# A change to a kernel

A Trainium2 kernel in raw Bass. Each change is traced through the code before it is run; then its result is given, and at the end why.

## The inputs

The reference program's inputs, by name, type and shape:

~~~text
x: float32 [128, 128, 512]
adj: bool [128, 128, 128]
L0_gnn_map_w: float32 [512, 512]
L0_gnn_map_b: float32 [512]
L0_gnn_q_w: float32 [512, 512]
L0_gnn_q_b: float32 [512]
L0_gnn_k_w: float32 [512, 512]
L0_gnn_k_b: float32 [512]
L0_gnn_gcn_map_w: float32 [512, 512]
L0_gnn_gcn_map_b: float32 [512]
L0_gnn_gcn_W: float32 [64, 64]
L1_gnn_Wq: float32 [512, 256]
L1_gnn_Wk: float32 [512, 256]
L1_gnn_Wv: float32 [512, 256]
L1_gnn_Wo: float32 [256, 512]
L1_gnn_bo: float32 [512]
~~~

## The kernel

This version passes the check below. Parts that the changes do not touch are left out, as marked.

~~~python
import math
from contextlib import ExitStack
import concourse.bass as bass
from concourse import mybir
F32 = mybir.dt.float32
U32 = mybir.dt.uint32
BF16 = mybir.dt.bfloat16
F16 = mybir.dt.float16
U8 = mybir.dt.uint8
ALU = mybir.AluOpType
ACT = mybir.ActivationFunctionType
AX_X = mybir.AxisListType.X
AX_XY = mybir.AxisListType.XY
RED = bass.bass_isa.ReduceOp
P = 128
# ... lines 16 to 18 left out
M, M_OUT, V, V_OUT, Q, K, LQ, LK, WO, LV, LV_OUT = range(11)
SCALED = 11
# ... lines 21 to 37 left out
BANKS = 4
# ... lines 39 to 47 left out
        self.bank, self.before, self.full, self.last = bank, before, full, last
# ... lines 49 to 51 left out
    units, used, last, full = {}, [0] * BANKS, [None] * BANKS, 0
    for place, (u, what, there) in enumerate(order):
        bank = place % BANKS
# ... lines 55 to 76 left out
    def unit(self, name, back=0):
        return self.units[self.n - back, name]
# ... lines 79 to 94 left out
def build(nc, x, adj, map_w, map_b, q_w, q_b, k_w, k_b, gcn_map_w, gcn_map_b, gcn_W, Wq, Wk, Wv, Wo, bo, out):
    B, S, D = x.shape
# ... lines 97 to 99 left out
    C = D // P
    INNER = Wq.shape[1]
    DH = 64
    H1 = INNER // DH
    C1 = INNER // P
    SCALE = float(DK) ** -0.5
# ... lines 106 to 108 left out
    with ExitStack() as ctx:
        def sb(name, shape, dt=F32):
            return ctx.enter_context(nc.sbuf_tensor(name, shape, dt))
        def sem(name):
            return ctx.enter_context(nc.semaphore(name))
        w_m = [sb(f"w_m_{s}", [P, C, D], F16) for s in ("hi", "lo")]
        w_q = [sb(f"w_q_{s}", [P, C, D], F16) for s in ("hi", "lo")]
        w_k = [sb(f"w_k_{s}", [P, C, D], F16) for s in ("hi", "lo")]
        w_v = [sb(f"w_v_{s}", [P, C, D], F16) for s in ("hi", "lo")]
# ... lines 118 to 130 left out
        scale = sb("scale", [P, SCALED])
# ... lines 132 to 146 left out
        bias_v = sb("bias_v", [P, D])
# ... lines 148 to 159 left out
        h_t = sb("h_t", [P, 2, 2, 2, C, P], F16)
# ... lines 161 to 224 left out
        s_ps = ctx.enter_context(nc.psum_tensor("s_ps", [P, 2, 4, P], F32))
        c_ps = ctx.enter_context(nc.psum_tensor("c_ps", [P, 2, 4 * P], F32))
        unit_ps = ctx.enter_context(nc.psum_tensor("unit_ps", [P, BANKS, 4 * P], F32))
        def av(a):
            return s_ps[:, a].rearrange("p b n -> p (b n)")[:, 0:4 * (DK + 1)].rearrange("p (h d) -> p h d", h=4)
        def head_at(place):
            return place % 4 * 2 + place // 4
# ... lines 232 to 237 left out
        cols_in = sem("cols_in")
        map_b_in = sem("map_b_in")
        bo_in = sem("bo_in")
        consts = sem("consts")
        ones_in = sem("ones_in")
# ... lines 243 to 248 stand in the diff
        x_in = [sem(f"x_in{i}") for i in range(2)]
        a_in = [sem(f"a_in{i}") for i in range(4)]
        xres_in = [sem(f"xres_in{i}") for i in range(2)]
        h_in = sem("h_in")
# ... lines 253 to 258 left out
        unit_full = sem("unit_full")
        unit_out = [sem(f"unit_out{i}") for i in range(BANKS)]
        s_full = sem("s_full")
# ... lines 262 to 278 left out
        masked = sem("masked")
# ... lines 280 to 294 left out
        q_lo = sem("q_lo")
# ... lines 296 to 321 left out
        st_q = e_ec[:, :, :, :].rearrange("p a h n -> p (a h n)").rearrange("p (c n) -> p c n", c=C)
        st_k = h1_t[:, :, :, :, :, :].rearrange("p g a s c n -> p (g a s c n)").bitcast(F32).rearrange("p (c n) -> p c n", c=C)
        st_gcn = qk_hl[:, :, :, :, :].rearrange("p a s c n -> p (a s c n)").bitcast(F32).rearrange("p (c n) -> p c n", c=C)
        st_l = [(h1_sb[:, :, :], Wo, w_o, WO),
                (x1[:, 4:6, :].rearrange("p a (c n) -> p (a c) n", c=2), Wq, w_lq, LQ),
# ... lines 327 to 347 stand in the diff
            def load_columns(dst, src, loaded):
                for c in range(C):
                    cols = slice(c * P, (c + 1) * P)
                    sp.dma_start(dst[:, :, cols], src[:, cols].rearrange("(c p) n -> p c n", p=P)).then_inc(loaded[c], 16)
            def load_column(dst, src):
                sp.dma_start(dst[:, :], src.rearrange("(c p) -> p c", p=P), allow_slow_non_contiguous=True).then_inc(cols_in, 16)
            def load_first_weights():
                for dst, src in ((col_map_b, map_b), (col_gb, gcn_map_b)):
                    sp.dma_start(dst[:, :], src.rearrange("(c p) -> p c", p=P),
                                 allow_slow_non_contiguous=True).then_inc(map_b_in, 16)
                sp.wait_ge(consts, 1)
# ... lines 359 to 366 stand in the diff
                for dst, src, _, _ in st_l:
                    sp.dma_start(dst, src.rearrange("(c p) n -> p c n", p=P)).then_inc(l_in, 16)
                sp.dma_start(bias_o[:, :], bo.rearrange("(a n) -> a n", a=1).broadcast_to([P, D])).then_inc(bo_in, 16)
            def turn_o1(s):
                if s.has(-5):
                    sp.wait_ge(o1_lo, s.at(lambda t: t - 5 + 1))
                    settle(sp, settled_sp, s.i)
                    if s.has(-7):
                        sp.wait_ge(unit_full, s.unit("wo", back=2).full)
# ... lines 376 to 379 left out
            def turn_h1(s):
                if s.has(-2):
# ... lines 382 to 384 left out
                    if s.has(-4 - back):
                        sp.wait_ge(unit_full, s.unit("lv", back=back).full)
# ... lines 387 to 389 left out
            def turn_p1(s, behind):
                if s.has(-behind):
                    sp.wait_ge(p1_lo, s.at(lambda t: t - behind + 1))
                    settle(sp, settled_sp, s.i)
                    if s.has(-behind - 2):
                        sp.wait_ge(unit_full, s.unit("o1e" if behind == 4 else "o1o", back=1).full)
# ... lines 396 to 399 left out
            def turn_e(s, part, ready):
                if s.has(0):
# ... lines 402 to 405 left out
                    sp.dma_start_transpose(ec_of(s)[:, part], e_hl_of(s)[:, part].rearrange("p h n -> p (h n)")).then_inc(
                        et_last if s.n == B - 1 else et_in, 16)
            def load_adj(s):
                if s.has(3):
                    wait(sp, blocked1, s.at(lambda t: t))
                    settle(sp, settled_sp, s.i)
                    wait(sp, ec_done, s.at(lambda t: t))
                    settle(sp, settled_sp, s.i)
                    sp.dma_start(adj_in[:, (s.n + 3) % 4, :], adj[s.graph(3)]).then_inc(a_in[(s.n + 3) % 4], 16)
# ... lines 415 to 419 left out
            def store(s):
                if s.has(-5):
                    u = s.unit("wo")
                    sp.wait_ge(unit_out[u.bank], u.before + 1)
                    settle(sp, settled_sp, s.i)
                    sp.dma_start(out[s.graph(-5)], ybuf[:, s.n % 2, :]).then_inc(y_out[s.n % 2], 16)
            def turn_x(s):
                for a in range(2):
                    if s.has(3 + a):
                        sp.wait_ge(h_lo, s.at(lambda t: t + 3 + a + 1))
                        settle(sp, settled_sp, s.i)
                        if s.has(0):
                            sp.wait_ge(unit_full, s.unit("vb", back=3).full)
                        settle(sp, settled_sp, s.i)
                        sp.dma_start_transpose(h_t[:, (s.n + 3) // 2 % 2, a].rearrange("p s c n -> p (s c) n"),
                                               h_hl[:, a].rearrange("p s n -> p (s n)")).then_inc(h_in, 16)
# ... lines 436 to 442 left out
            def slot(s):
                if s.odd:
                    turn_h1(s)
                    load_adj(s)
# ... lines 447 to 453 left out
                else:
                    turn_o1(s)
                    turn_h1(s)
                    load_adj(s)
# ... lines 458 to 463 left out
            load_x(Slot(-5, None, B))
            load_columns(st_map, map_w, map_in)
# ... lines 466 to 474 stand in the diff
            a, b, c, d, e, f, g = late_slots(B)
            turn_o1(a)
# ... lines 477 to 508 left out
        def _(pool):
# ... lines 510 to 559 left out
            def e_lower(s):
                if s.has(0):
                    pool.wait_ge(e_hi, s.at(lambda t: t + 1))
                    nc.gpsimd.tensor_tensor(e_hl[:, 1], e_sb[:, :, :], e_hl[:, 0], ALU.subtract).then_inc(e_lo, 1)
            def v_lower(s):
                for a in range(2):
                    if s.has(a):
                        pool.wait_ge(v_hi, s.at(lambda t: t + a + 1))
                        nc.gpsimd.tensor_tensor(v_sb[:, 1, (s.n + a) % 4, :, 0:DK],
                                                v_rows_sb[:, a, :].rearrange("p (h d) -> p h d", h=H),
                                                v_sb[:, 0, (s.n + a) % 4, :, 0:DK], ALU.subtract).then_inc(v_lo, 1)
# ... lines 571 to 616 left out
            def m_lower(s):
                if s.has(2):
                    b = (s.n + 2) // 2 % 2
                    pool.wait_ge(m_hi, s.at(lambda t: (t + 2) // 2 + 1))
                    nc.gpsimd.tensor_tensor(m_hl[:, b, 1], m_sb[:, :, :], m_hl[:, b, 0], ALU.subtract).then_inc(m_lo, 1)
            def norm_l1(s):
                if s.has(-1):
                    before = s.at(lambda t: 4 * (t - 1))
# ... lines 625 to 629 left out
                    pool.wait_ge(ln1_step, before + 2)
                    nc.gpsimd.tensor_tensor(rstd1[:, :], ve1[:, :], minus_half[:, 0:1], ALU.pow).then_inc(ln1_step, 1)
                    pool.wait_ge(ln1_step, before + 3)
                    nc.gpsimd.tensor_tensor(shift1[:, :], nm1[:, :], rstd1[:, :], ALU.mult).then_inc(ln1_step, 1)
            def norm_l0(s):
                if s.has(4):
                    before = s.at(lambda t: 4 * ((t + 4) // 2))
# ... lines 637 to 641 left out
                    pool.wait_ge(ln0_step, before + 2)
                    nc.gpsimd.tensor_tensor(rstd0[:, :], ve0[:, :], minus_half[:, 0:2], ALU.pow).then_inc(ln0_step, 1)
                    pool.wait_ge(ln0_step, before + 3)
                    nc.gpsimd.tensor_tensor(shift0[:, :], nm0[:, :], rstd0[:, :], ALU.mult).then_inc(ln0_step, 1)
            def slot(s):
                if s.odd:
                    h1_lower(s)
                    squares_last(s)
                    keep_and_block(s)
# ... lines 651 to 654 left out
                    q_lower(s, 1)
                    e_lower(s)
# ... lines 657 to 662 stand in the diff
                    keep_and_block(s)
                    result_base(s)
                    p1_lower(s, 4)
                    e_lower(s)
                    m_lower(s)
                    p1_lower(s, 3)
                    norm_l1(s)
                    norm_l0(s)
            norm_l0(Slot(-4, None, B))
# ... lines 672 to 675 left out
            early, before_0 = Slot(-2, None, B), Slot(-1, None, B)
            norm_l0(early)
            m_lower(early)
            squares_last(before_0)
            x_lower(before_0)
            pool.wait_ge(scale_done, 2)
            keep_and_block(before_0)
            q_lower(before_0, 0)
            norm_rows(before_0)
            q_lower(before_0, 1)
# ... lines 686 to 689 left out
            v_lower(a)
            norm_l1(a)
            h1_lower(b)
            keep_and_block(a)
# ... lines 694 to 718 left out
        def _(act):
# ... lines 720 to 727 left out
            def scores_exp(s):
                if s.has(0):
                    wait(act, den_done, s.at(lambda t: t - 1))
                    act.wait_ge(mx_done, s.at(lambda t: t + 1))
                    nc.scalar.activation(neg_mx[:, :], mx[:, :], ACT.Copy, bias=LOG_EXP_SCALE, scale=-SCALE).then_inc(neg_mx_done, 1)
                    act.wait_ge(neg_mx_done, s.at(lambda t: t + 1))
                    exp_rows(e_of(s), neg_mx[:, :], H, e_done, row_sum[:, s.n % 2, :])
# ... lines 735 to 744 left out
            def e_upper(s):
                if s.has(0):
                    act.wait_ge(ec_done, s.at(lambda t: t + 1))
                    if not s.late or s.n == B - 2:
                        wait(act, et_in, s.at(lambda t: 32 * t))
                    nc.scalar.activation(e_hl_of(s)[:, 0], e_of(s)[:, :, :], ACT.Copy).then_inc(e_hi, 1)
            def v_upper(s, name, ahead):
                if s.has(ahead):
                    u = s.unit(name)
                    act.wait_ge(unit_out[u.bank], u.before + 1)
                    wait(act, av_full, s.at(lambda t: t + ahead - 3))
                    nc.scalar.activation(v_sb[:, 0, (s.n + ahead) % 4, :, 0:DK],
                                         v_rows_sb[:, s.n % 2 + ahead - 2, :].rearrange("p (h d) -> p h d", h=H),
                                         ACT.Copy).then_inc(v_hi, 1)
# ... lines 759 to 792 left out
            def o1_upper(s, behind):
                if s.has(-behind):
# ... lines 795 to 798 left out
                    nc.scalar.activation(o_hl[:, b, 0, :], o1_sb[:, b, :], ACT.Copy).then_inc(o1_hi, 1)
            def qk_upper(s, name, src, dst, half, done):
                if s.has(1):
                    u = s.unit(f"{name}{2 * half}{2 * half + 1}")
                    act.wait_ge(unit_out[u.bank], u.before + 1)
                    wait(act, s_full, s.at(lambda t: t + 1))
                    c = slice(2 * half, 2 * half + 2)
                    nc.scalar.activation(dst[:, 0, c, :], src[:, c, :], ACT.Copy).then_inc(done, 1)
            def squares(s):
                if s.has(2):
                    u = s.unit("m23")
                    act.wait_ge(unit_out[u.bank], u.before + 1)
                    if s.has(0):
                        act.wait_ge(unit_full, s.unit("norm", back=1).full)
                    nc.scalar.activation(sq_t[:, :, :], m_sb[:, :, :], ACT.Square).then_inc(squared, 1)
            def m_upper(s):
                if s.has(2):
                    b = (s.n + 2) // 2 % 2
                    u = s.unit("m23")
                    act.wait_ge(unit_out[u.bank], u.before + 1)
                    wait(act, c_full, s.at(lambda t: t))
                    nc.scalar.activation(m_hl[:, b, 0], m_sb[:, :, :], ACT.Copy).then_inc(m_hi, 1)
            def lqk_upper(s, name, dst, k):
                if s.has(-3):
                    u = s.unit(name)
                    act.wait_ge(unit_full, u.full)
                    if s.has(-5):
                        act.wait_ge(unit_full, s.unit("s1b", back=1).full)
                    nc.scalar.activation(dst[:, 0].rearrange("p c n -> p (c n)"), unit_ps[:, u.bank, :], ACT.Copy,
                                         scale=unscale[:, k:k + 1]).then_inc(lqk_hi, 1)
            def slot(s):
                if s.odd:
                    x_rows(s)
                    scores_exp(s)
# ... lines 833 to 835 left out
                    e_upper(s)
                    o1_upper(s, 4)
                    qk_upper(s, "k", k_sb, k_hl, 0, k_hi)
                    lqk_upper(s, "lq", lq_hl, LQ)
                    qk_upper(s, "k", k_sb, k_hl, 1, k_hi)
# ... lines 841 to 846 stand in the diff
                    e_upper(s)
# ... lines 848 to 855 stand in the diff
                    h1_upper(s)
                    v_upper(s, "vb", 3)
            def split_upper(kind, dst, c, k, scaled):
                ps, _, _, full = prep_at(kind, c)
                act.wait_ge(scale_done, scaled)
                act.wait_ge(prep_full, full)
# ... lines 862 to 871 stand in the diff
                act.wait_ge(x_in[a], 16)
                nc.scalar.activation(xa[:, a, :], xa[:, a, :], ACT.Relu, bias=shift0[:, a:a + 1],
                                     scale=rstd0[:, a:a + 1]).then_inc(h_done, 1)
                act.wait_ge(h_done, a + 1)
                nc.scalar.activation(h_hl[:, a, 0, :], xa[:, a, :], ACT.Copy).then_inc(h_hi, 1)
            for c in range(C):
                split_upper("turn_m", w_m, c, M, 1)
# ... lines 879 to 907 stand in the diff
            over_slots(act, B, slot)
            a, b, c, d, e, f, g = late_slots(B)
            scores_exp(a)
            h1_rows(a)
            h1_upper(a)
            e_upper(a)
            lv_upper(a)
            scores_exp(b)
            e_upper(b)
# ... lines 917 to 939 left out
        def _(dve):
            def scores_mask(s):
                if s.has(0):
# ... lines 943 to 945 left out
                    nc.vector.scalar_tensor_tensor(
                        out=e_of(s), in0=adj_in[:, s.n % 4, :].unsqueeze(1).broadcast_to([P, H, P]),
                        scalar=-BLOCKED, in1=s_ps[:, :, :, :].rearrange("p a b n -> p (a b) n"), op0=ALU.mult,
                        op1=ALU.add).then_inc(masked, 1)
# ... lines 950 to 953 left out
            def gate(s):
                if s.has(0):
                    dve.wait_ge(e_done, s.at(lambda t: t + 1))
                    dve.wait_ge(c_full, s.at(lambda t: t + 1))
                    nc.vector.scalar_tensor_tensor(
                        out=e_of(s), in0=c_ps[:, :, :].rearrange("p a (b n) -> p (a b) n", b=4),
                        scalar=0.0, in1=e_of(s), op0=ALU.is_gt,
                        op1=ALU.mult).then_inc(ec_done, 1)
            def e_lower(s):
                if s.has(0):
                    dve.wait_ge(e_hi, s.at(lambda t: t + 1))
                    nc.vector.tensor_tensor(e_hl_of(s)[:, 1], e_of(s), e_hl_of(s)[:, 0], ALU.subtract).then_inc(e_lo, 1)
# ... lines 966 to 992 left out
            def m_features(s, half):
                if s.has(2):
                    wait(dve, m_lo, s.at(lambda t: (t + 2) // 2))
                    wait(dve, squared, s.at(lambda t: (t + 2) // 2))
                    features(s, f"m{2 * half}{2 * half + 1}", m_sb, 2 * half, m_factor[:, 0:1], bias_m)
            def q_features(s, half):
                if s.has(1):
                    wait(dve, q_lo, s.at(lambda t: t + 1 - 1 + half))
                    features(s, f"q{2 * half}{2 * half + 1}", q_sb, 2 * half, qk_factor[:, 0:1], col_qb)
            def k_features(s, half):
                if s.has(1):
                    features(s, f"k{2 * half}{2 * half + 1}", k_sb, 2 * half, qk_factor[:, 1:2], col_kb)
            def k_lower(s, half):
                if s.has(1):
                    dve.wait_ge(k_hi, s.at(lambda t: t + 1 + half + 1))
                    c = slice(2 * half, 2 * half + 2)
                    nc.vector.tensor_tensor(k_hl[:, 1, c, :], k_sb[:, c, :], k_hl[:, 0, c, :], ALU.subtract).then_inc(k_lo, 1)
            def v_features(s, name, a):
                if s.has(2 + a):
                    u = s.unit(name)
                    dve.wait_ge(unit_full, u.full)
                    wait(dve, v_lo, s.at(lambda t: t + a + 1))
                    nc.vector.scalar_tensor_tensor(out=v_rows_sb[:, a, :], in0=unit_ps[:, u.bank, :], scalar=v_scale[:, 0:1],
                                                   in1=bias_v[:, :], op0=ALU.mult, op1=ALU.add).then_inc(unit_out[u.bank], 1)
# ... lines 1017 to 1063 left out
            def square_rest(s):
                if s.has(2):
                    dve.wait_ge(squared, s.at(lambda t: (t + 2) // 2 + 1))
                    nc.vector.tensor_tensor(sq_rest[:, :, :], sq_t[:, :, :], sq_parts[0], ALU.subtract).then_inc(sq_rest_done, 1)
            def threshold_rows(s):
                if s.has(1):
# ... lines 1070 to 1073 left out
                    nc.vector.tensor_tensor(norm_r[:, :, :, :].rearrange("p g c n -> p (g c) n"),
                                            unit_ps[:, u.bank, P:2 * P].unsqueeze(1).broadcast_to([P, 2 * C, P]),
                                            norm_mask[:, :].unsqueeze(2).broadcast_to([P, 2 * C, P]),
                                            ALU.mult).then_inc(unit_out[u.bank], 1)
            def attended(s):
                if s.has(-1):
# ... lines 1080 to 1095 left out
                    for a in range(2):
                        dve.wait_ge(av_scaled, s.at(lambda t: 2 * (t - 1) + a + 1))
                        ins = nc.vector.scalar_tensor_tensor(
                            out=x1[:, r, :].rearrange("p (c a d) -> p a c d", a=2, d=DK)[:, a], in0=av(a)[:, :, 0:DK], scalar=0.0,
                            in1=xres[:, b, :].rearrange("p (c a d) -> p a c d", a=2, d=DK)[:, a], op0=ALU.max, op1=ALU.add)
                    ins.then_inc(x1_done, 1)
# ... lines 1102 to 1110 left out
            def result(s):
                if s.has(-5):
                    u = s.unit("wo")
                    dve.wait_ge(unit_full, u.full)
                    dve.wait_ge(y_base, s.at(lambda t: t - 4))
# ... lines 1116 to 1154 stand in the diff
                    m_features(s, 1)
                    attended(s)
                    result(s)
                    x1_stats(s)
# ... lines 1159 to 1164 stand in the diff
                nc.vector.tensor_reduce(largest[:, n:n + 1], src, axis, ALU.max,
                                        apply_absolute_value=True).then_inc(largest_done, 1)
            def peaks(kind, n, k):
                ps, _, _, full = prep_at(kind, 0)
                dve.wait_ge(prep_full, full)
                nc.vector.tensor_reduce(peak[0:n, k:k + 1], ps[0:n, 0:P], AX_X, ALU.max).then_inc(peak_done, 1)
            def tops(kind):
                ps, out, _, full = prep_at(kind, 1)
                dve.wait_ge(prep_full, full)
                return ps[:, P:2 * P], out
            def scales(cols, step):
                dve.wait_ge(limit_step, step)
                nc.vector.reciprocal(scale[:, cols], limit[:, cols]).then_inc(limit_step, 1)
                dve.wait_ge(limit_step, step + 1)
                nc.vector.tensor_scalar(scale[:, cols], scale[:, cols], TOP, None, ALU.mult).then_inc(limit_step, 1)
# ... lines 1180 to 1196 left out
            def scale_m():
                top, out = tops("top_m")
                nc.vector.tensor_reduce(limit[:, M:M + 1], top[:, 0:C], AX_X, ALU.max).then_inc(limit_step, 1)
# ... lines 1200 to 1205 left out
            def scale_m_out():
                nc.vector.tensor_scalar(m_up[:, :], scale[:, M_OUT:M_OUT + 1], 0.5, None, ALU.mult).then_inc(limit_step, 1)
                nc.vector.tensor_scalar(m_down[:, :], limit[:, M_OUT:M_OUT + 1], 2.0 / TOP, None, ALU.mult).then_inc(limit_step, 1)
                dve.wait_ge(limit_step, 8)
                nc.vector.tensor_tensor(m_factor[:, :], unscale[:, M:M + 1], m_up[:, :], ALU.mult).then_inc(limit_step, 1)
                nc.vector.tensor_scalar(bias_m[:, :], col_map_b[:, :], m_up[:, 0:1], None, ALU.mult).then_inc(limit_step, 1)
                nc.vector.tensor_scalar(least_norm[:, :], m_up[:, :], m_up[:, 0:1], COS_EPS * COS_EPS, ALU.mult,
                                        ALU.mult).then_inc(limit_step, 1)
            def scale_v():
                top, out = tops("top_v")
# ... lines 1216 to 1236 left out
                top, out = tops("top_q")
# ... lines 1238 to 1245 left out
                top, out = tops("top_k")
# ... lines 1247 to 1254 left out
                top, out = tops("top_l")
# ... lines 1256 to 1258 left out
            def scale_l():
# ... lines 1260 to 1264 left out
                nc.vector.tensor_tensor(v_scale[:, 1:2], scale[:, LV_OUT:LV_OUT + 1], unscale[:, LV:LV + 1],
# ... lines 1266 to 1273 left out
            def split_lower(kind, dst, c, k, n):
                ps, out, _, _ = prep_at(kind, c)
                dve.wait_ge(prep_hi, n + c + 1)
                ins = nc.vector.scalar_tensor_tensor(out=dst[1][:, c, :], in0=ps, scalar=scale[:, k:k + 1],
                                                     in1=dst[0][:, c, :], op0=ALU.mult, op1=ALU.subtract)
                ins.then_inc(out or m_split, 1)
            def l1_weights_lower(n):
                src, _, lw, k = st_l[n]
                dve.wait_ge(lw_hi, n + 1)
                nc.vector.scalar_tensor_tensor(out=lw[1][:, :, :], in0=src, scalar=scale[:, k:k + 1],
                                               in1=lw[0][:, :, :], op0=ALU.mult,
                                               op1=ALU.subtract).then_inc(lw_done, 1)
            early, before_0 = Slot(-2, None, B), Slot(-1, None, B)
            x_stats(Slot(-4, None, B))
# ... lines 1288 to 1292 left out
            ps, out, _, full = prep_at("turn_gcn")
            dve.wait_ge(prep_full, full)
            nc.vector.tensor_copy(gcn_bd_t[:, :], ps[:, 0:P]).then_inc(out, 1)
# ... lines 1296 to 1344 stand in the diff
            over_slots(dve, B, slot)
            a, b, c, d, e, f, g = late_slots(B)
            scores_mask(a)
            attended(a)
            x1_stats(a)
            scores_mask(b)
            gate(a)
            l1_mask(a, 4)
            l1_max(a, 4)
            e_lower(a)
# ... lines 1355 to 1358 left out
            gate(b)
            e_lower(b)
# ... lines 1361 to 1391 left out
        def _(pe):
            pe.wait_ge(consts, 7)
            def start_prep(kind, c=0):
                ps, out, before, _ = prep_at(kind, c)
                if out:
                    wait(pe, out, before)
                return ps
            def turn(kind, src, c):
                ps = start_prep(kind, c)
                for i in range(C):
                    ins = nc.tensor.transpose(ps[:, i * P:(i + 1) * P], src[:, i, c * P:(c + 1) * P], ident[:, :])
                ins.then_inc(prep_full, 1)
            def evicted(kind, parts=C):
                for c in range(parts):
                    _, out, before, _ = prep_at(kind, c)
                    pe.wait_ge(out, before + 1)
            def gather_top(kind, first, n):
                nc.tensor.transpose(start_prep(kind, 0)[0:n, 0:P], largest[:, first:first + n], ident[:, :]).then_inc(prep_full, 1)
            def spread_top(kind, n, k):
                pe.wait_ge(peak_done, k + 1)
                nc.tensor.matmul(prep_at(kind, 1)[0][:, P:P + n], peak[0:n, k:k + 1].broadcast_to([n, P]), ident[0:n, 0:n],
                                 start=True, stop=True).then_inc(prep_full, 1)
            for c in range(C):
                pe.wait_ge(map_in[c], 16)
                turn("turn_m", st_map, c)
            pe.wait_ge(gcn_in, 32)
            nc.tensor.transpose(start_prep("turn_gcn")[:, 0:P], gcn_bd[:, :], ident[:, :]).then_inc(prep_full, 1)
            def make_v(c):
                ps = start_prep("make_v", c)
                pe.wait_ge(gm_in[c], 16)
                for i in range(C):
                    ins = nc.tensor.matmul(ps[:, i * P:(i + 1) * P], st_gcn[:, i, c * P:(c + 1) * P], gcn_bd_t[:, :],
                                           start=True, stop=True)
                ins.then_inc(prep_full, 1)
            def start_unit(s, name):
                u = s.unit(name)
                wait(pe, unit_out[u.bank], u.before)
                if u.last and u.last[1] == "s1a":
# ... lines 1430 to 1444 stand in the diff
                    ins = nc.tensor.matmul(ps, h[:, a, i, :], w[b][:, i, :], start=n == 0,
                                           stop=n == len(passes) - 1)
                return ins
            def row_pairs(outs, mv, st, cols, last=True):
                for c in range(len(outs[0])):
                    for n, (a, b) in enumerate(((0, 0), (0, 1), (1, 0))):
                        for half in range(2):
                            r = slice(half * DK, (half + 1) * DK)
                            ins = nc.tensor.matmul(outs[half][c], st[r, a, c, cols], mv[r, b, c, cols],
                                                   start=n == 0 and (last or c == 0), stop=last and n == 2)
                return ins
            def columns(g):
                return slice(g * P, (g + 1) * P)
            def scores(s):
                if s.has(0):
                    pe.wait_ge(k_lo, s.at(lambda t: 2 * (t // 2 + 1)))
                    pe.wait_ge(q_lo, s.at(lambda t: 2 * (t // 2 + 1)))
                    wait(pe, x1_done, s.at(lambda t: t - 1))
                    row_pairs([[s_ps[:, a, c, :] for c in range(C)] for a in range(2)], k_hl, q_hl,
                              columns(s.n % 2)).then_inc(s_full, 1)
            def cosines(s):
                if s.has(0):
                    wait(pe, ec_done, s.at(lambda t: t))
                    parts = m_hl[:, s.n // 2 % 2]
                    row_pairs([[c_ps[:, a, c * P:(c + 1) * P] for c in range(C)] for a in range(2)], parts, parts,
                              columns(s.n % 2), last=False)
                    u = s.unit("nt", back=1 + s.n % 2)
                    pe.wait_ge(unit_out[u.bank], u.before + 1)
                    for a in range(2):
                        r = slice(a * DK, (a + 1) * DK)
                        ins = nc.tensor.matmul(c_ps[:, a, :], norm_t[r, :], norm_r[r, s.n % 2].rearrange("p c n -> p (c n)"),
                                               start=False, stop=True)
                    ins.then_inc(c_full, 1)
            def l1_scores(s):
                if s.has(-4):
                    u = s.unit("lk", back=1)
                    pe.wait_ge(unit_out[u.bank], u.before + 1)
                    banks = [start_unit(s, "s1a"), start_unit(s, "s1b")]
                    for g in range(2):
                        ins = row_pairs([[banks[a][:, (g * C1 + c) * P:(g * C1 + c + 1) * P] for c in range(C1)]
                                         for a in range(2)], lk_hl, lq_hl, columns(g))
                        ins.then_inc(unit_full, 1)
            def weighted_sums(s):
                if s.has(-1):
# ... lines 1489 to 1492 left out
                    wait(pe, masked, s.at(lambda t: t + 1) if s.has(0) else 0)
                    for p in range(H):
                        for n, (a, b) in enumerate(((0, 0), (0, 1), (1, 0))):
                            ins = nc.tensor.matmul(av(p // 4)[:, p % 4, :], (e_last_t if s.n == B else ec_t)[:, a, p, :],
                                                   v_sb[:, b, (s.n - 1) % 4, head_at(p), 0:DK + 1], start=n == 0, stop=n == 2)
                    ins.then_inc(av_full, 1)
            def norms(s):
                if s.has(1):
                    pe.wait_ge(sq_last_done, s.at(lambda t: (t + 1) // 2 + 1))
                    ps = start_unit(s, "norm")
# ... lines 1503 to 1516 left out
            def l1_sums(s, behind):
                if s.has(-behind):
# ... lines 1519 to 1524 left out
                    for p in range(H1):
                        for n, (a, b) in enumerate(((0, 0), (0, 1), (1, 0))):
                            h = p % C1 * 2 + p // C1
                            ins = nc.tensor.matmul(ps[:, h * (DH + 1):(h + 1) * (DH + 1)], p1_t[:, g % 2, a, p, :],
                                                   lv_sb[:, b, g % 4, h, 0:DH + 1], start=n == 0, stop=n == 2)
                    ins.then_inc(unit_full, 1)
            def output(s):
                if s.has(-5):
                    b = (s.n - 5) % 2
                    pe.wait_ge(o1_in[b], s.at(lambda t: 16 * ((t - 5) // 2 + 1)))
                    ps = start_unit(s, "wo")
                    rows(ps, w_o, o_t[:, b]).then_inc(unit_full, 1)
            def m_part(s, half):
                if s.has(2):
                    pe.wait_ge(h_in, s.at(lambda t: 16 * (t + 4)))
                    features(s, f"m{2 * half}{2 * half + 1}", w_m, 2 * half, h_t[:, (s.n + 2) // 2 % 2])
            def qk_part(s, name, w, half):
                if s.has(1):
                    pe.wait_ge(m_lo, s.at(lambda t: (t + 1) // 2 + 1))
                    ps = start_unit(s, f"{name}{2 * half}{2 * half + 1}")
                    parts = m_hl[:, (s.n + 1) // 2 % 2]
                    for c in (2 * half, 2 * half + 1):
                        passes = [(i, a, b) for b in range(2) for i in range(C) for a in range(2 - b)]
                        for n, (i, a, b) in enumerate(passes):
                            ins = nc.tensor.matmul(ps[:, c % 2 * 2 * P:(c % 2 + 1) * 2 * P], w[a][:, i, c * P:(c + 1) * P],
                                                   parts[:, b, i, :], start=n == 0, stop=n == len(passes) - 1)
                    ins.then_inc(unit_full, 1)
            def v_part(s, name, a):
                if s.has(2 + a):
                    ps = start_unit(s, name)
                    rows(ps, w_v, h_t[:, (s.n + 2) // 2 % 2, a]).then_inc(unit_full, 1)
            def l1_values(s):
                if s.has(-4):
                    ps = start_unit(s, "lv")
                    for a in range(2):
                        ins = rows(ps[:, a * INNER:(a + 1) * INNER], w_lv, h1_t[:, (s.n - 4) // 2 % 2, a])
                    ins.then_inc(unit_full, 1)
            def lqk_part(s, name, w):
                if s.has(-3):
                    pe.wait_ge(h1_in, s.at(lambda t: 16 * (t - 1)))
                    features(s, name, w, 0, h1_t[:, (s.n - 3) // 2 % 2])
# ... lines 1566 to 1571 stand in the diff
                    qk_part(s, "q", w_q, 0)
                    l1_sums(s, 5)
                    qk_part(s, "q", w_q, 1)
# ... lines 1575 to 1577 left out
                    qk_part(s, "k", w_k, 0)
                    lqk_part(s, "lq", w_lq)
                    qk_part(s, "k", w_k, 1)
                    turn_norms(s)
                    lqk_part(s, "lk", w_lk)
# ... lines 1583 to 1590 stand in the diff
                    l1_values(s)
                    v_part(s, "vb", 1)
            early, before_0 = Slot(-2, None, B), Slot(-1, None, B)
            pe.wait_ge(largest_done, C + 1)
            gather_top("top_m", MAP, C + 1)
            spread_top("top_m", C + 1, 0)
# ... lines 1597 to 1638 stand in the diff
            pe.wait_ge(prep_out[0], len(SMALL))
            over_slots(pe, B, slot)
# ... lines 1641 to 1688 left out
~~~

## The check

Each version is built for the chip and then run in the instruction-level simulator with its race detector on. The run must end, and the outputs must be finite and agree with the reference within bounds. A version can fail by a data race, a semaphore race, a deadlock, NaN or inf, wrong values, a read of memory that it has not written, or a refusal by the build. The simulator fills memory that was never written with NaN and refuses most reads of bytes that still belong to an earlier tile.

## Change 1, to the kernel above

~~~diff
--- before.py
+++ after.py
@@ -243,6 +243,7 @@
         prep_full = sem("prep_full")
         prep_hi = sem("prep_hi")
         prep_out = [sem(f"prep_out{i}") for i in range(PREP_BANKS)]
+        last_out = sem("last_out")
         m_split = sem("m_split")
         lw_hi = sem("lw_hi")
         lw_done = sem("lw_done")
@@ -327,21 +328,26 @@
                 (x1[:, 6:8, :].rearrange("p a (c n) -> p (a c) n", c=2), Wk, w_lk, LK),
                 (p1_sb[:, :, :, :].rearrange("p b h n -> p (b h n)").rearrange("p (c n) -> p c n", c=C), Wv, w_lv, LV)]
         PREP = ([("turn_m", c) for c in range(C)] + [("turn_gcn", 0), ("top_m", 0), ("top_m", 1)]
-                + [("make_v", c) for c in range(3)] + [("top_v", 0), ("top_v", 1), ("top_q", 0), ("top_q", 1), ("make_v", 3), ("bias_v", 0)]
-                + [("turn_q", c) for c in range(3)] + [("top_k", 0), ("turn_q", 3), ("top_k", 1)] + [("turn_k", c) for c in range(C)]
+                + [("make_v", c) for c in range(C)] + [("top_v", 0), ("top_v", 1), ("top_q", 0), ("bias_v", 0), ("top_q", 1)]
+                + [("turn_q", c) for c in (3, 0, 1, 2)] + [("top_k", 0), ("top_k", 1)] + [("turn_k", c) for c in (3, 0, 1, 2)]
                 + [("top_l", 0), ("top_l", 1)])
-        SMALL = ("turn_gcn", "top_m", "top_v", "top_q", "bias_v", "top_k", "top_l")
+        SMALL = ("turn_gcn", "top_m", "top_v", "top_q", "top_k", "top_l")
         STAGED = ("make_v", "turn_q", "turn_k")
+        FREE_UNIT = {"make_v": 0, "turn_q": 2, "turn_k": 1}
         ONES = 14
         def prep_at(kind, part=0):
             full = PREP.index((kind, part)) + 1
             if kind == "turn_m":
                 return unit_ps[:, part], None, 0, full
+            if kind == "bias_v":
+                return unit_ps[:, FREE_UNIT["make_v"]], last_out, 1, full
             if kind in SMALL:
                 return s_ps[:, 0].rearrange("p b n -> p (b n)"), prep_out[0], SMALL.index(kind), full
-            place = STAGED.index(kind) * C + part
-            bank = (s_ps[:, 1].rearrange("p b n -> p (b n)"), c_ps[:, 0], c_ps[:, 1])[place % 3]
-            return bank, prep_out[1 + place % 3], place // 3, full
+            stage = STAGED.index(kind)
+            if part == C - 1:
+                return unit_ps[:, FREE_UNIT[kind]], last_out, 0 if stage == 0 else stage + 1, full
+            bank = (s_ps[:, 1].rearrange("p b n -> p (b n)"), c_ps[:, 0], c_ps[:, 1])[part]
+            return bank, prep_out[1 + part], stage, full
         block = ctx.enter_context(nc.Block())
         @block.sync
         def _(sp):
@@ -359,8 +365,8 @@
                 for a in range(2):
                     sp.dma_start(gcn_bd[a * DK:(a + 1) * DK, a * DK:(a + 1) * DK], gcn_W).then_inc(gcn_in, 16)
                 load_columns(st_gcn, gcn_map_w, gm_in)
+            def load_other_weights():
                 load_columns(st_q, q_w, q_in)
-            def load_other_weights():
                 sp.dma_start(st_k, k_w.rearrange("(c p) n -> p c n", p=P)).then_inc(k_in, 16)
                 for dst, src in ((col_qb, q_b), (col_kb, k_b)):
                     load_column(dst, src)
@@ -466,9 +472,9 @@
             load_first_weights()
             first = Slot(-3, None, B)
             turn_x(first)
-            load_adj(first)
             load_x(first)
             load_other_weights()
+            load_adj(first)
             for n in (-2, -1):
                 slot(Slot(n, None, B))
             over_slots(sp, B, slot)
@@ -657,6 +663,12 @@
                     result_base(s)
                     norm_l1(s)
                     o1_lower(s, 4)
+                elif s.n == 0:
+                    v_lower(s)
+                    keep_and_block(s)
+                    m_lower(s)
+                    norm_l0(s)
+                    e_lower(s)
                 else:
                     h1_lower(s)
                     v_lower(s)
@@ -841,6 +853,17 @@
                     lqk_upper(s, "lk", lk_hl, LK)
                     h1_rows(s)
                     h1_upper(s)
+                elif s.n == 0:
+                    m_upper(s)
+                    squares(s)
+                    l1_weights_upper(0)
+                    scores_exp(s)
+                    l1_weights_upper(1)
+                    e_upper(s)
+                    v_upper(s, "va", 2)
+                    v_upper(s, "vb", 3)
+                    l1_weights_upper(2)
+                    l1_weights_upper(3)
                 else:
                     scores_exp(s)
                     l1_exp(s, 4)
@@ -848,8 +871,6 @@
                     m_upper(s)
                     l1_exp(s, 3)
                     squares(s)
-                    if s.n == 0:
-                        l1_weights_upper()
                     v_upper(s, "va", 2)
                     lv_upper(s)
                     h1_rows(s)
@@ -862,10 +883,10 @@
                 nc.scalar.activation(dst[0][:, c, :], ps, ACT.Copy, scale=scale[:, k:k + 1]).then_inc(prep_hi, 1)
             def squares_of(src, n, junk):
                 nc.scalar.activation(junk, src, ACT.Square, accum_out=largest[:, n:n + 1]).then_inc(square_sum, 1)
-            def l1_weights_upper():
+            def l1_weights_upper(n):
+                src, _, lw, k = st_l[n]
                 act.wait_ge(scale_done, 5)
-                for src, _, lw, k in st_l:
-                    nc.scalar.activation(lw[0][:, :, :], src, ACT.Copy, scale=scale[:, k:k + 1]).then_inc(lw_hi, 1)
+                nc.scalar.activation(lw[0][:, :, :], src, ACT.Copy, scale=scale[:, k:k + 1]).then_inc(lw_hi, 1)
             early, before_0 = Slot(-2, None, B), Slot(-1, None, B)
             act.wait_ge(ln0_step, 4)
             for a in range(2):
@@ -879,29 +900,27 @@
             for c in range(C):
                 act.wait_ge(q_in[c], 16)
             squares_of(st_q, QW, w_q[0][:, :, :])
-            for c in range(3):
+            for c in range(C):
                 split_upper("make_v", w_v, c, V, 2)
             act.wait_ge(k_in, 16)
             squares_of(st_k, KW, w_k[0][:, :, :])
             m_upper(early)
-            split_upper("make_v", w_v, 3, V, 2)
-            squares(early)
             act.wait_ge(square_sum, 1)
             for c in range(C):
                 split_upper("turn_q", w_q, c, Q, 3)
+            squares(early)
             x_rows(before_0)
+            v_upper(early, "va", 2)
+            v_upper(early, "vb", 3)
             act.wait_ge(square_sum, 2)
-            for c in range(3):
+            for c in range(C):
                 split_upper("turn_k", w_k, c, K, 4)
             qk_upper(before_0, "q", q_sb, q_hl, 0, q_hi)
-            split_upper("turn_k", w_k, 3, K, 4)
             act.wait_ge(l_in, 16 * len(st_l))
             for n, (src, _, lw, _) in enumerate(st_l):
                 squares_of(src, L_FIRST + n, lw[0][:, :, :])
             act.wait_ge(square_sum, 2 + len(st_l))
             qk_upper(before_0, "q", q_sb, q_hl, 1, q_hi)
-            v_upper(early, "va", 2)
-            v_upper(early, "vb", 3)
             qk_upper(before_0, "k", k_sb, k_hl, 0, k_hi)
             qk_upper(before_0, "k", k_sb, k_hl, 1, k_hi)
             act.wait_ge(ones_in, ONES)
@@ -1116,39 +1135,48 @@
                     nc.vector.scalar_tensor_tensor(out=ybuf[:, s.n % 2, :], in0=unit_ps[:, u.bank, :], scalar=y_scale[:, 0:1],
                                                    in1=ybuf[:, s.n % 2, :], op0=ALU.mult,
                                                    op1=ALU.add).then_inc(unit_out[u.bank], 1)
+            def first_slot(s):
+                scale_l()
+                m_features(s, 0)
+                m_features(s, 1)
+                scores_mask(s)
+                square_rest(s)
+                v_features(s, "va", 0)
+                x_stats(s)
+                gate(s)
+                v_features(s, "vb", 1)
             def slot(s):
+                if s.n == 0:
+                    first_slot(s)
+                    return
                 scores_mask(s)
                 if s.odd:
                     q_features(s, 0)
                     o1_rows(s, 5)
                     q_features(s, 1)
+                    if s.n == 1:
+                        l1_weights_lower(0)
                     gate(s)
                     o1_rows(s, 4)
                     norm_sums(s)
                     attended(s)
                     k_features(s, 0)
-                    if s.n == 1:
-                        l1_weights_lower(0)
                     x1_stats(s)
                     k_lower(s, 0)
                     lqk_lower(s, "lq", lq_hl, LQ, 0)
-                    if s.n == 1:
-                        l1_weights_lower(1)
                     k_features(s, 1)
                     k_lower(s, 1)
                     threshold_rows(s)
                     lqk_lower(s, "lk", lk_hl, LK, 1)
                     result(s)
                 else:
-                    if s.n == 0:
-                        scale_l()
                     if s.n == 2:
-                        l1_weights_lower(2)
+                        l1_weights_lower(1)
                     l1_mask(s, 4)
                     l1_max(s, 4)
                     m_features(s, 0)
                     if s.n == 2:
-                        l1_weights_lower(3)
+                        l1_weights_lower(2)
                     l1_mask(s, 3)
                     gate(s)
                     l1_max(s, 3)
@@ -1159,6 +1187,8 @@
                     v_features(s, "va", 0)
                     x_stats(s)
                     lv_lower(s)
+                    if s.n == 2:
+                        l1_weights_lower(3)
                     square_rest(s)
                     v_features(s, "vb", 1)
             def largest_of(n, src, axis):
@@ -1296,49 +1326,45 @@
             peaks("top_m", C + 1, 0)
             scale_m()
             for c in range(C):
+                split_lower("turn_m", w_m, c, M, 0)
+            for c in range(C):
                 dve.wait_ge(gm_in[c], 16)
             largest_of(GM, st_gcn, AX_XY)
             largest_of(GM + 1, gcn_bd[:, :], AX_X)
             largest_of(GM + 2, col_gb[:, :], AX_X)
+            scale_m_out()
+            peaks("top_v", 3, 1)
+            x_stats(early)
+            scale_v()
+            m_features(early, 0)
+            peaks("top_q", 1, 2)
             for c in range(C):
-                split_lower("turn_m", w_m, c, M, 0)
-                if c == 1:
-                    peaks("top_v", 3, 1)
-            scale_m_out()
-            scale_v()
-            for c in range(3):
                 split_lower("make_v", w_v, c, V, C)
-            peaks("top_q", 1, 2)
-            m_features(early, 0)
-            x_stats(early)
             m_features(early, 1)
             scale_q()
-            split_lower("make_v", w_v, 3, V, C)
-            square_rest(early)
             ps, out, _, full = prep_at("bias_v")
             dve.wait_ge(prep_full, full)
             nc.vector.tensor_scalar(bias_v[:, :], ps, scale[:, V_OUT:V_OUT + 1], None, ALU.mult).then_inc(out, 1)
             dve.wait_ge(out, prep_at("bias_v")[2] + 1)
-            dve.wait_ge(cols_in, 32)
+            for c in range(C):
+                split_lower("turn_q", w_q, c, Q, 2 * C)
+            square_rest(early)
             peaks("top_k", 1, 3)
-            for c in range(3):
-                split_lower("turn_q", w_q, c, Q, 2 * C)
             v_features(early, "va", 0)
-            split_lower("turn_q", w_q, 3, Q, 2 * C)
             scale_k()
             v_features(early, "vb", 1)
-            for c in range(3):
+            dve.wait_ge(cols_in, 32)
+            q_features(before_0, 0)
+            for c in range(C):
                 split_lower("turn_k", w_k, c, K, 3 * C)
-            q_features(before_0, 0)
-            split_lower("turn_k", w_k, 3, K, 3 * C)
             q_features(before_0, 1)
             norm_sums(before_0)
             k_features(before_0, 0)
+            k_lower(before_0, 0)
+            k_features(before_0, 1)
             peaks("top_l", 4, 4)
-            k_lower(before_0, 0)
+            k_lower(before_0, 1)
             tops_l()
-            k_features(before_0, 1)
-            k_lower(before_0, 1)
             dve.wait_ge(ones_in, ONES)
             threshold_rows(before_0)
             dve.wait_ge(ones_in, ONES)
@@ -1430,15 +1456,17 @@
                     both = s.units[u.last[0], "s1b"]
                     pe.wait_ge(unit_out[both.bank], both.before + 1)
                 return unit_ps[:, u.bank]
+            def feature_chunk(ps, w, c, place, h):
+                out = ps[:, place * 2 * P:(place + 1) * 2 * P].rearrange("p (a n) -> p a n", a=2)
+                passes = [(i, a, b) for i in range(C) for a, b in ((0, 0), (0, 1), (1, 0))]
+                for n, (i, a, b) in enumerate(passes):
+                    ins = nc.tensor.matmul(out, w[a][:, i, c * P:(c + 1) * P], h[:, :, b, i, :],
+                                           start=n == 0, stop=n == len(passes) - 1)
+                return ins
             def features(s, name, w, c0, h):
                 ps = start_unit(s, name)
-                for c in (c0, c0 + 1):
-                    out = ps[:, (c - c0) * 2 * P:(c - c0 + 1) * 2 * P].rearrange("p (a n) -> p a n", a=2)
-                    passes = [(i, a, b) for i in range(C) for a, b in ((0, 0), (0, 1), (1, 0))]
-                    for n, (i, a, b) in enumerate(passes):
-                        ins = nc.tensor.matmul(out, w[a][:, i, c * P:(c + 1) * P], h[:, :, b, i, :],
-                                               start=n == 0, stop=n == len(passes) - 1)
-                ins.then_inc(unit_full, 1)
+                feature_chunk(ps, w, c0, 0, h)
+                feature_chunk(ps, w, c0 + 1, 1, h).then_inc(unit_full, 1)
             def rows(ps, w, h):
                 passes = [(i, a, b) for i in range(w[0].shape[1]) for a, b in ((0, 0), (0, 1), (1, 0))]
                 for n, (i, a, b) in enumerate(passes):
@@ -1566,6 +1594,9 @@
             def slot(s):
                 if s.n == 3:
                     pe.wait_ge(lw_done, len(st_l))
+                if s.n == 0:
+                    m_part(s, 0)
+                    m_part(s, 1)
                 scores(s)
                 cosines(s)
                 if s.odd:
@@ -1583,8 +1614,9 @@
                     output(s)
                 else:
                     l1_scores(s)
-                    m_part(s, 0)
-                    m_part(s, 1)
+                    if s.n > 0:
+                        m_part(s, 0)
+                        m_part(s, 1)
                     weighted_sums(s)
                     output(s)
                     v_part(s, "va", 0)
@@ -1597,42 +1629,48 @@
             pe.wait_ge(prep_out[0], 1)
             for c in range(3):
                 make_v(c)
+            pe.wait_ge(m_split, C)
+            make_v(3)
+            pe.wait_ge(h_in, 32)
+            ps = start_unit(early, "m01")
+            h = h_t[:, (early.n + 2) // 2 % 2]
+            feature_chunk(ps, w_m, 0, 0, h)
             pe.wait_ge(largest_done, C + 4)
             gather_top("top_v", GM, 3)
+            feature_chunk(ps, w_m, 1, 1, h).then_inc(unit_full, 1)
             spread_top("top_v", 3, 1)
-            pe.wait_ge(m_split, C)
-            m_part(early, 0)
+            m_part(early, 1)
             pe.wait_ge(square_sum, 1)
             gather_top("top_q", QW, 1)
-            m_part(early, 1)
-            spread_top("top_q", 1, 2)
-            make_v(3)
+            evicted("make_v")
             ps = start_prep("bias_v")
             for c in range(C):
                 ins = nc.tensor.matmul(ps[:, c * P:(c + 1) * P], col_gb[:, c:c + 1].broadcast_to([P, P]), gcn_bd_t[:, :],
                                        start=True, stop=True)
             ins.then_inc(prep_full, 1)
-            for c in range(3):
+            spread_top("top_q", 1, 2)
+            m01 = early.unit("m01")
+            pe.wait_ge(unit_out[m01.bank], m01.before + 1)
+            for c in (3, 0, 1, 2):
                 turn("turn_q", st_q, c)
-            evicted("make_v")
             v_part(early, "va", 0)
             pe.wait_ge(square_sum, 2)
             gather_top("top_k", KW, 1)
-            turn("turn_q", st_q, 3)
             v_part(early, "vb", 1)
             spread_top("top_k", 1, 3)
-            for c in range(3):
-                turn("turn_k", st_k, c)
             evicted("turn_q")
             qk_part(before_0, "q", w_q, 0)
-            turn("turn_k", st_k, 3)
+            va = early.unit("va")
+            pe.wait_ge(unit_out[va.bank], va.before + 1)
+            for c in (3, 0, 1, 2):
+                turn("turn_k", st_k, c)
             qk_part(before_0, "q", w_q, 1)
             norms(before_0)
             evicted("turn_k")
             qk_part(before_0, "k", w_k, 0)
+            qk_part(before_0, "k", w_k, 1)
             pe.wait_ge(square_sum, 2 + len(st_l))
             gather_top("top_l", L_FIRST, 4)
-            qk_part(before_0, "k", w_k, 1)
             spread_top("top_l", 4, 4)
             pe.wait_ge(ones_in, ONES)
             turn_norms(before_0)
~~~

### Trace

1. The hunks, in order.
 - Semaphore `last_out` is new.
 - `PREP` is reordered, `SMALL` loses `bias_v`, and `FREE_UNIT` and `prep_at` move part 3 of each staged kind, with `bias_v`, into `unit_ps` banks 0, 2, 1.
 - SP: `st_q` loads and `load_adj(first)` move later.
 - Pool and ACT get an `s.n == 0` branch; `l1_weights_upper` takes one tensor at a time.
 - ACT setup: part 3 splits join their loops; `squares(early)` and `v_upper(early)` move.
 - DVE: `first_slot`, moved `l1_weights_lower`, reordered setup.
 - PE: `feature_chunk`, slot 0 `m_part` before `scores`, reordered setup.

2. Do `prep_full` numbers match PE issue order? PE issues turn_m 0-3, turn_gcn, top_m 0/1, make_v 0-2, make_v(3), top_v gather, top_v spread, top_q gather, bias_v, top_q spread, turn_q 3,0,1,2, top_k 0/1, turn_k 3,0,1,2, top_l 0/1. `PREP` lists exactly this. The feature chunks put between them increment only `unit_full`.

3. `last_out` values: make_v 3 starts at 0, bias_v waits 1, turn_q 3 (stage 1) waits 2, turn_k 3 (stage 2) waits 3. DVE increments in the order make_v c=3, bias_v, turn_q c=3, turn_k c=3. `evicted` waits 1, 3 and 4 for part 3. The DVE wait after bias_v is `last_out` >= 2. All agree, and a single engine increments it.

4. `prep_out[0]`: indices are turn_gcn 0, top_m 1, top_v 2, top_q 3, top_k 4, top_l 5, and the tail waits `len(SMALL)` = 6. `prep_out[1..3]` count 1, 2, 3 across the stages. No stale count remains.

5. Can a prep tile meet a unit in the same bank? The order list is left out, so unit banks cannot be read directly. With every unit name counted in an even slot (s1a, s1b, m01, m23, wo, va, lv, vb), m01 is bank 2, m23 3, va 1, vb 3, and bank 0 is idle. This fits the new waits: `pe.wait_ge(unit_out[m01.bank], m01.before + 1)` precedes turn_q 3 in bank 2, and the va wait precedes turn_k 3 in bank 1. A dense count would put m01 on make_v's bank 0; that residual risk stays open.

6. Under that reading q01 in bank 0 follows turn_q 3, which waited `last_out` >= 2, so bias_v is out. q23 in bank 2 follows `evicted("turn_q")`. `norms(before_0)` starts before `evicted("turn_k")`; its bank would be 3 or 0, not turn_k's 1. make_v 3 follows `m_split` >= C, so turn_m has left bank 0. ACT reads of these banks precede DVE's through `prep_hi`, hence precede the next PE write.

7. Setup deadlock, first part. DVE `peaks("top_v")` needs PE past make_v 3 and chunk 0, thus `m_split` 4 and `h_in` 32. The four turn_m splits now precede it on DVE, and `h_in` comes from the first ACT/Pool/SP work. `scale_v` needs the spread, which follows chunk 1 and `peak_done` 2. `m_features(early, 0)` then finds m01 full.
 `peaks("top_q")` needs `square_sum` 1, which ACT reaches before its make_v splits. PE's `evicted("make_v")` needs the four DVE splits, which follow that peak and need only `scale_done` 2. Then bias_v, spread and `scale_q` run. No cycle.

8. Second part. ACT turn_q splits need `scale_done` 3 and PE's turn_q; PE needs bias_v evicted, after `scale_q`. `squares(early)` follows those splits and DVE's `square_rest(early)` follows its own. PE then does va, gather top_k, vb, spread; DVE does peaks, va, `scale_k`, vb, matching. ACT's `v_upper(early)` precedes the turn_k splits, but DVE evicts va and vb before its turn_k splits.
 PE issues q0 before turn_k, and DVE drains q0 first. ACT's `qk_upper` k0 needs only k_features 0; k_lower 0 follows. k1 precedes gather top_l on PE; DVE has k_features 1 before `peaks("top_l")`. This closes.

9. Is data ready after the moved loads? `turn` of st_q has no `q_in` wait of its own, but PE has passed `square_sum` >= 1, which ACT increments after `q_in`; st_k likewise through 2. `load_adj(first)` at n=-3 has counts at or below 0 to wait for; Pool meets `a_in` later. `dve.wait_ge(cols_in, 32)` moves behind `scale_k`; `scale_k`'s body is left out. The printed consumers of `col_qb` and `col_kb`, `q_features` and `k_features`, follow the wait.

10. Could `h_in` 32 be met by the second pair? The second `x_rows(before_0)` follows ACT's turn_q splits, which follow PE's 32 wait. In slot 0 the wait is 64; the next pair needs `norm_l0(0)`, hence `x_stats(0)`, which follows `m_features`, hence PE's passed wait. Ordered.

11. Slot 0. Dropped calls whose guards are printed (`norm_l1`, `attended`, `result`) concern graphs below 0. `result_base`, `h1_lower` and `h1_rows` have bodies left out. Pool `v_lower` needs `v_hi` 1 and 2 from the early uppers; DVE va and vb need `v_lo` 1 and 2. m_features needs `m_lo` 1 and `squared` 1. ACT `m_upper` and `squares` need those features. `squares` waits for `norm` to be full before overwriting sq_t, so square_rest(0) overwrites sq_rest after its old readers. x_stats precedes gate on DVE, while Pool has norm_l0 before e_lower: same direction.

12. The l1 weights. ACT raises `lw_hi` to 4 in slot 0. DVE lowers at slot 1 (Wo, before `x1_stats`, so before h1_rows can overwrite h1_sb), and at slot 2 (x1 rows 4-7, then p1_sb). At slot 2 l1_mask's -3 and -4 name no graph, so p1_sb is still the weight. PE waits `lw_done` 4 at slot 3, after DVE slot 2; nothing in DVE slot 2 needs PE slot 3.

13. New operands: ACT and DVE read PSUM, PE writes fp32 into one 2 KiB bank. Per the Trainium skill's PSUM page, `first_mm` clears the whole bank's bits without clearing data; chunk 1 starts after chunk 0 is complete, and the top_v gather between them is in s_ps. Legal.

14. Weighing: no printed line yields a cycle or an unordered access. The riskiest new access is turn_k 3 or make_v 3 in a unit bank; `m_split`, `last_out` and the `unit_out` wait of va close it under the bank assignment that the new waits fit. A left-out unit order, or a bias read in `scale_k`, would show as a race. The forecast is a pass.

Verdict before the run: it passes the check (chance of passing: 75 in 100).

### Result

The version failed with a data race.

~~~text
PsumBankConflict: PSUM bank conflict (core 0): PE WRITE(s_ps) and the earlier DVE READ(s_ps) both use PSUM bank 0, partitions 0-31, and nothing orders them: the earlier instruction is DVE instruction #105 and engine PE is only synchronized with DVE instructions through #104.
Prior Instruction I-15840 : DVE TensorScalarPtr wait:S[s_full]>=1 out=[dt.float32@e_ec_set:[[2048, 128], [1, 1024]]] in=[dt.uint8@adj_in_set:[[512, 128], [0, 8], [1, 128]], -1000000000000000000000000000000, dt.float32@s_ps_set:[[1024, 128], [1, 1024]]] op0=AluOpType.mult reverse0=False op1=AluOpType.add reverse1=False apply_transpose=False is_tensor_scalar_addr=False is_scalar_tensor_tensor=True is_tensor_tensor_scan=False negate_second_output=False  update:S[masked]++1
Current Instruction I-24897 :  PE Matmult wait:S[q_lo]>=2 out=[dt.float32@s_ps_set:[[1024, 128], [1, 128]]] in=[dt.float16@qk_hl_set+2176:[[4096, 64], [1, 128]], dt.float16@qk_hl_set+128:[[4096, 64], [1, 128]]] start_tensor_calc=True stop_tensor_calc=False tile_size=(64, 128) tile_position=(0, 0) 
~~~

## Trying a fix

The DVE instruction with `s_full` >= 1 is `scores_mask` of slot 0 reading `s_ps`. The PE matmul with `q_lo` >= 2 and operand offset 128 is `scores` of slot 1, using `columns(1)`. Its waits `k_lo` >= 2, `q_lo` >= 2 and `x1_done` >= 0 say nothing of that mask. `weighted_sums`, which waits for `masked`, is skipped in slot 0. Before the change the mask preceded `m_features` on DVE, so waits on evicted units likely covered it. `first_slot` puts both `m_features` before the mask, so PE reaches only #104 while the mask is #105. A repair must order every `scores` write after the previous mask: `masked` >= t. Waiting in `scores` keeps the new DVE order. The twin, `cosines`, already waits `ec_done` >= t for `c_ps`; later slots get the order from `weighted_sums`.

~~~diff
--- before.py
+++ after.py
@@ -1489,4 +1489,5 @@
                     pe.wait_ge(q_lo, s.at(lambda t: 2 * (t // 2 + 1)))
                     wait(pe, x1_done, s.at(lambda t: t - 1))
+                    wait(pe, masked, s.at(lambda t: t))
                     row_pairs([[s_ps[:, a, c, :] for c in range(C)] for a in range(2)], k_hl, q_hl,
                               columns(s.n % 2)).then_inc(s_full, 1)
~~~

`scores_mask` raises `masked` once per graph, so count t covers the masks of graphs 0 to t - 1 before graph t is written. Slot 0 waits for nothing, as in `cosines`. No cycle appears: mask 0 needs `s_full` 1 and the slot 0 features, all issued by PE before slot 1, and later slots already passed the count in `weighted_sums`. What weighs against a pass is a second unordered access in the rearranged slot 0 or setup that this stop hid. Chance of passing: 80 in 100.

The patched version passed the check.

The run confirms that waiting for `masked` >= t in `scores` removes the conflict and that no second fault stops this check; the patched version was not run on a chip. The patch cures the fault and keeps the new DVE order. It bites only in slot 1: from slot 2 on, `x1_done` and `weighted_sums` already give this order. That waits on evicted units covered it before rests on the left-out bank order, as the try's "likely" says.

## Why change 1 failed

By the Trainium skill's PSUM page, two engines that use one PSUM bank and quadrant must be ordered. Before the change `scores_mask` came first in DVE's slot, so a wait in `start_unit` on a later eviction likely covered it by accident; the bank order is left out.

On a chip nothing else holds the matmul back. By that page an overlap raises `PSUM_COLLISION` and can spoil the read; a late mask would read graph 1's scores.

The trace in hindsight. Step 11 is where it went wrong. It walked slot 0's dropped calls and feature semaphores but never took up the other side of moving `scores_mask(s)` behind `m_features(s, 1)`: when `s_ps` is free again. The printed waits of `scores` at n=1 do not cover that mask, which was enough to raise the question of what else orders it.

The only units that PE starts in slot 0 after `scores(0)` are va and vb. In step 5's inferred bank order their waits cover only evictions that now come before the mask. That order is not confirmed by the run.

Step 14's "no printed line yields a cycle or an unordered access" is thus false, and its riskiest access, the part 3 tiles, is not the pair reported.

To carry over. When a PSUM read moves later on its engine, find a wait, at the next writer of those banks or earlier in the writer's queue, on that read or on something ordered after it, and evaluate its count in the first slots, where a threshold of 0 orders nothing.
